# A change to a kernel

A Trainium2 kernel in Tile. Each change is traced through the code before it is run; then its result is given, and at the end why.

## The inputs

From the reference program:

~~~python
kernel_name = 'mk_xattn_ffn_d1_seqx_r4_6fd75a'
~~~

The reference program's inputs, by name, type and shape:

~~~text
x: float32 [1, 2048, 256]
ctx_1024: float32 [1, 1601, 256]
mask_BxS2_bk0: bool [1, 1601]
L0_xattn_ln_x_g: float32 [256]
L0_xattn_ln_x_b: float32 [256]
L0_xattn_ln_l_g: float32 [256]
L0_xattn_ln_l_b: float32 [256]
L0_xattn_q_gamma: float32 [64]
L0_xattn_k_gamma: float32 [64]
L0_xattn_W_q: float32 [256, 256]
L0_xattn_W_kv: float32 [256, 512]
L0_xattn_W_out: float32 [256, 256]
L0_xattn_b_out: float32 [256]
L0_ffn_w1: float32 [1024, 256]
L0_ffn_conv_w: float32 [1024, 1, 3]
L0_ffn_conv_b: float32 [1024]
L0_ffn_w2: float32 [256, 1024]
~~~

## The kernel

This version passes the check below. Parts that the changes do not touch are left out, as marked.

~~~python
import math
from contextlib import ExitStack
import concourse.bass as bass
import concourse.tile as tile
from concourse import mybir
from concourse.bass import ts
from concourse.masks import make_identity
from concourse._compat import with_exitstack
F32 = mybir.dt.float32
BF16 = mybir.dt.bfloat16
I32 = mybir.dt.int32
U8 = mybir.dt.uint8
AF = mybir.ActivationFunctionType
ALU = mybir.AluOpType
AX = mybir.AxisListType
PSUM = bass.MemoryType.PSUM
P = 128
FMAX = 3.4028234663852886e38
MAGIC = 12582912.0
LN_EPS = 1e-5
LAG = 30.0
RMS_EPS = 1e-8
QUANT_EPS = 1e-5
# ... lines 24 to 46 left out
):
    nc = tc.nc
    _, NL, D = x.shape
    NX = latent_ctx.shape[1]
    DH = q_gamma.shape[0]
    H = D // DH
    NPAIR = H * DH // P
    ND = D // P
    HID = w1.shape[0]
    NH = HID // P
    NQB = NL // P
    G = 256
    QPG = G // P
    NG = NL // G
    QW = 512
    NU = NL // QW
    NSUB = QW // P
# ... lines 64 to 66 left out
    out_t = out.rearrange("o (n p) d -> p (o n) d", p=P)
    NCB = (NX + P - 1) // P
    NLB = NL // P
    NKB = NCB + NLB
    NK = NKB * P
    const = ctx.enter_context(tc.tile_pool(name="const", bufs=1))
    sm = ctx.enter_context(tc.tile_pool(name="sm", bufs=4))
    ident = const.tile([P, P], F32, name="ident")
    make_identity(nc, ident)
    ones = const.tile([P, P], F32, name="ones")
    nc.gpsimd.memset(ones, 1.0)
    ones16 = const.tile([P, P], BF16, name="ones16")
    nc.vector.memset(ones16, 1.0)
    neg_half = const.tile([P, 2 * H], F32, name="neg_half")
    nc.gpsimd.memset(neg_half, -0.5)
    def inverse_root(x, floor, op, rows, shape, gpsimd=nc.gpsimd):
        gpsimd.tensor_scalar(x, x, floor, None, op)
        e = neg_half[:rows, : shape[-1]] if len(shape) == 1 else neg_half[
            :rows, : shape[0] * shape[1]
        ].rearrange("p (a b) -> p a b", a=shape[0])
        gpsimd.tensor_tensor(x, x, e, ALU.pow)
    wo_sb = const.tile([P, ND, D], F32, name="wo_sb")
    bo_sb = const.tile([P, D], F32, name="bo_sb")
    w1T = const.tile([P, ND, HID], BF16, name="w1T")
    w2T = const.tile([P, NH, D], BF16, name="w2T")
    cw_sb = const.tile([P, NH, 3], F32, name="cw_sb")
    cb_sb = const.tile([P, NH], F32, name="cb_sb")
    w_mean = const.tile([P, 2], F32, name="w_mean")
    maskc = const.tile([P, NCB], F32, name="maskc")
    OFF = 16
    xq_all = const.tile([P, ND, NL + 2 * OFF], BF16, name="xq_all")
    units1 = const.tile([P, NQB], F32, name="units1")
    for edge in (OFF - 1, OFF + NL):
        nc.gpsimd.memset(xq_all[:, :, edge : edge + 1], 0.0)
    q_un = [const.tile([P, NPAIR * QW], F32, name=f"q_un{g}") for g in range(NU)]
    qT = [t.rearrange("p (j q) -> p j q", j=NPAIR) for t in q_un]
    x1 = [q_un[qb // NSUB].rearrange("p (s d) -> p s d", d=D)[:, qb % NSUB, :] for qb in range(NQB)]
    NC = QW // 32
    sel = const.tile([P, NC], F32, name="sel")
# ... lines 106 to 108 left out
    second = const.tile([P, 1], F32, name="second")
# ... lines 110 to 112 left out
    att = ExitStack()
    keys = att.enter_context(tc.tile_pool(name="keys", bufs=1))
    kT = keys.tile([P, NPAIR, NK], F32, name="kT")
    v_sb = keys.tile([P, NKB, D], F32, name="v_sb")
# ... lines 117 to 119 left out
    mxp = att.enter_context(tc.tile_pool(name="mxp", bufs=1 if behind is None else 2))
    ps_1 = ctx.enter_context(tc.tile_pool(name="ps_1", bufs=1, space=PSUM))
    ps_b = att.enter_context(tc.tile_pool(name="ps_b", bufs=3, space=PSUM))
    ps_o = att.enter_context(tc.tile_pool(name="ps_o", bufs=1, space=PSUM))
    def big(name):
        return ps_b.tile([P, 2, 512], F32, tag="big", name=name)
    def bank(name, shape, dtype=F32):
        return ps_1.tile(shape, dtype, tag="bank", name=name)
    def halves(hh):
        return slice(hh * DH, (hh + 1) * DH)
    class InOrder:
        def __init__(self, engine):
            self.engine = engine
        def __getattr__(self, name):
            def call(*args, **kwargs):
                return tc.keep_in_program_order(getattr(self.engine, name)(*args, **kwargs))
            return call
    tensor, vector = InOrder(nc.tensor), InOrder(nc.vector)
    scalar, gpsimd = InOrder(nc.scalar), InOrder(nc.gpsimd)
    units = [(g, pr) for g in range(NU) for pr in range(NPAIR)]
    looked = [NCB] if behind is not None else [*range(NCB, NKB), *range(NCB)]
    NLK = len(looked)
    mxs = {}
    if behind is not None:
        lag = const.tile([P, len(units) * NKB], F32, name="lag")
    def raw_scores(u, j, st, start=True, tensor=tensor):
        g, pr = units[u]
        for hh in range(2):
            tensor.matmul(
                st[:, hh, :], kT[halves(hh), pr, ts(j, P)], qT[g][halves(hh), pr, :],
                start=start, stop=True,
            )
    def look(u, n, free=False):
        j = looked[n]
        if n == 0:
            mxs[u] = mxp.tile([P, 2, NC, NLK], F32, tag="mxs", name="mxs")
        st = big("sa")
        raw_scores(u, j, st, tensor=nc.tensor if free else tensor)
        if j < NCB:
            sg = mxp.tile([P, 2, QW], F32, tag="sg", name="sg")
            (nc.scalar if free else scalar).activation(
                sg, st, AF.Identity, bias=maskc[:, j : j + 1]
            )
            st = sg
        (nc.vector if free else vector).tensor_reduce(
            mxs[u][:, :, :, n], st.rearrange("p h (c i) -> p h c i", i=32), AX.X, ALU.max,
            apply_transpose=True,
        )
    shifts = {}
    def column_maxima(u, vector=vector):
        m1 = sm.tile([P, 2 * NC], F32, tag="m1", name="m1", bufs=2)
        vector.tensor_reduce(
            m1, mxs.pop(u).rearrange("p h c j -> p (h c) j"), AX.X, ALU.max
        )
        m4 = sm.tile([P, 4, 2 * NC], F32, tag="m4", name="m4", bufs=2)
        vector.tensor_copy(m4, m1.unsqueeze(1).to_broadcast([P, 4, 2 * NC]))
        return m4
    def transpose_maxima(m4, tensor=tensor):
        tp = bank("tpm", [P, 2, P])
        tensor.transpose(tp[:, 0, :], m4.rearrange("p a b -> p (a b)"), ident)
        return tp
    def row_maxima(tp, vector=vector):
        nm = sm.tile([P, 32], F32, tag="nm", name="nm", bufs=2)
        hi = sm.tile([P, 32], BF16, tag="hi", name="hi", bufs=2)
        for dst in (hi, nm):
            vector.tensor_reduce(
                dst, tp[:, 0, :].rearrange("p (a i) -> p i a", a=4), AX.X, ALU.max,
                negate=True,
            )
        return tp, nm, hi
    def place_maxima(u, tp, nm, hi, vector=vector):
        val = tp[:, 1, :32]
        vector.scalar_tensor_tensor(val, hi, second, nm, ALU.mult, ALU.add)
        rows = sm.tile([P, NC, 32], BF16, tag="rows", name="rows", bufs=2)
        vector.tensor_tensor(
            rows, val.unsqueeze(1).to_broadcast([P, NC, 32]),
            sel.unsqueeze(2).to_broadcast([P, NC, 32]), ALU.mult,
        )
        shifts[u] = rows.rearrange("p c i -> p (c i)")
    with tc.tile_pool(name="pro", bufs=1, side="right") as pro, tc.tile_pool(
        name="pw", bufs=2, side="right"
    ) as pw:
# ... lines 202 to 208 left out
        def load(i):
            latent, t0, nb, rows = groups[i]
            t = pw.tile([P, 4, D], F32, tag="tok", name="tok", bufs=8)
# ... lines 212 to 221 left out
        def column(name, src):
            t = pro.tile([P, ND], F32, name=name)
            nc.scalar.dma_start(t, src.rearrange("(c p) -> p c", p=P))
            return t
        def head_column(name, src):
            t = pro.tile([P, 1], F32, name=name)
            for i in range(P // DH):
                nc.scalar.dma_start(t[i * DH : (i + 1) * DH, :], src.rearrange("(d o) -> d o", o=1))
            return t
        lg, lb = column("lg", ln_l_g), column("lb", ln_l_b)
        wkv_sb = pro.tile([P, ND, 2 * D], F32, name="wkv_sb")
        nc.scalar.dma_start(wkv_sb, w_kv.rearrange("(c p) o -> p c o", p=P))
        wq_sb = pro.tile([P, ND, D], F32, name="wq_sb")
# ... lines 235 to 237 left out
        mask8c = pro.tile([P, NCB], U8, name="mask8c")
# ... lines 239 to 249 left out
        def normalize(i):
            latent, _, nb, rows = groups[i]
            t = toks[i]
            st = pw.tile([P, 4, 6], F32, tag="st", name="st")
            mv = pw.tile([P, 4, 2], F32, tag="mv", name="mv")
            rs = pw.tile([P, 4], F32, tag="rs", name="rs")
            for b in range(nb):
                nc.vector.bn_stats(st[:rows, b, :], t[:rows, b, :])
                nc.vector.bn_aggr(mv[:rows, b, :], st[:rows, b, :])
            r, v = rs[:rows, :nb], mv[:rows, :nb, 1]
            if latent:
                nc.vector.tensor_scalar(r, v, 1.0 + LN_EPS, None, ALU.mult)
                inverse_root(r, LN_EPS * LN_EPS, ALU.add, rows, (nb,))
            else:
                nc.vector.tensor_copy(r, v)
                inverse_root(r, LN_EPS, ALU.add, rows, (nb,))
            for b in range(nb):
                nc.vector.tensor_scalar(
                    t[:rows, b, :], t[:rows, b, :], mv[:rows, b, 0:1], rs[:rows, b : b + 1],
                    ALU.subtract, ALU.mult,
                )
        feats = {}
        def to_features(i):
            latent, _, nb, rows = groups[i]
            g, b_ = (lg, lb) if latent else (xg, xb)
            n = nb * rows
            t = toks.pop(i)
            feats[i] = pw.tile([P, ND, 512], F32, tag="feat", name="feat")
            tp = big("tp")
            for c in range(ND):
                for b in range(nb):
                    nc.tensor.transpose(
                        tp[:, c, b * rows : (b + 1) * rows], t[:rows, b, ts(c, P)],
                        ident[:rows, :rows],
                    )
                nc.scalar.activation(
                    feats[i][:, c, :n], tp[:, c, :n], AF.Identity,
                    bias=b_[:, c : c + 1], scale=g[:, c : c + 1],
                )
        later = []
        def head_norm(src, nb, rows, gamma, dst, then):
            raw = pw.tile([P, 2, D], F32, tag="raw", name="raw", bufs=4)
            sq = pw.tile([P, 2, D], F32, tag="sq", name="sq")
            ss = pw.tile([P, 2, H], F32, tag="ss", name="ss", bufs=4)
# ... lines 294 to 301 left out
            def finish():
                nn = pw.tile([P, 2, D], F32, tag="nn", name="nn")
# ... lines 304 to 308 left out
                tp = ps_o.tile([P, NPAIR, 2 * P], F32, tag="ot", name="tph")
# ... lines 310 to 318 left out
        def project_kv(j, nb, rows, feat, c0):
# ... lines 320 to 330 left out
            )
        def project_q(qb, feat, c0):
            qp = bank("qp", [P, 2, D])
            for b in range(2):
                for c in range(ND):
                    nc.tensor.matmul(
                        qp[:, b, :], feat[:, c, c0 + b * P : c0 + (b + 1) * P], wq_sb[:, c, :],
                        start=(c == 0), stop=(c == ND - 1),
                    )
            g, s = divmod(qb, NSUB)
            head_norm(qp, 2, P, qg, qT[g][:, :, s * P : (s + 2) * P], lambda: None)
# ... lines 342 to 352 left out
        def fetch_weights():
            for i, w in enumerate((w1, w2)):
                src = w.rearrange("(k a p) d -> p k a d", p=P, k=2)
                for k in range(2):
                    t = pro.tile([P, 4 * D], F32, name=f"w_sb{i}{k}")
                    nc.sync.dma_start(t.rearrange("p (a d) -> p a d", d=w.shape[1]), src[:, k])
                    w_parts[i].append(t)
        def weight_steps(i):
            part = pro.tile([P, 2], F32, name=f"part{i}")
            wr = pro.tile([P, 1], F32, name=f"wr{i}")
            wi = pro.tile([P, NH * D], BF16, name=f"wi{i}")
            wm = w_mean[:, i : i + 1]
            for k, f in enumerate(w_parts[i]):
                nc.vector.tensor_reduce(
                    part[:, k : k + 1], f, AX.X, ALU.add, apply_absolute_value=True
                )
            yield
            tot = bank("tot", [P, 1])
            for k in range(2):
                nc.tensor.matmul(tot, ones, part[:, k : k + 1], start=(k == 0), stop=(k == 1))
            nc.vector.tensor_scalar(wm, tot, 1.0 / (D * HID), QUANT_EPS, ALU.mult, ALU.max)
            nc.vector.reciprocal(wr, wm)
            yield
            for k, f in enumerate(w_parts[i]):
                nc.vector.tensor_scalar(f, f, wr, MAGIC, ALU.mult, ALU.add)
                nc.vector.tensor_scalar(f, f, MAGIC + 1.0, MAGIC - 1.0, ALU.min, ALU.max)
                nc.vector.tensor_scalar(wi[:, ts(k, 4 * D)], f, -MAGIC, None, ALU.add)
                yield
            w3 = wi.rearrange("p (a d) -> p a d", d=(w1, w2)[i].shape[1])
            for k in range(ND):
                for n in range(NH):
                    if i == 0:
                        nc.sync.dma_start(w1T[:, k, ts(n, P)], w3[:, n, ts(k, P)], transpose=True)
                    else:
                        nc.sync.dma_start(w2T[:, n, ts(k, P)], w3[:, k, ts(n, P)], transpose=True)
            yield
        def first_maxima():
            for n in range(NLK):
                look(0, n, free=True)
            mx = transpose_maxima(column_maxima(0, nc.vector), nc.tensor)
            place_maxima(0, *row_maxima(mx, nc.vector), nc.vector)
        weight_work = [step for i in range(2) for step in [weight_steps(i)] * 5]
        normalize(0)
        nc.vector.tensor_scalar(qg, qg, DH ** -0.5, None, ALU.mult)
        to_features(0)
        normalize(1)
# ... lines 399 to 418 left out
        for step in weight_work:
# ... lines 420 to 423 left out
    FRONT, MID, END, LATE = range(4)
    def at(k, call, when):
        plan.setdefault((k, when), []).append(call)
    def quant_scales(amax, n, vector=nc.vector):
        vector.tensor_scalar(amax, amax, QUANT_EPS, None, ALU.max)
        sc = sm.tile([P, QPG], F32, tag="qsc", name="qsc")
        vector.reciprocal(sc[:, :n], amax)
        vector.tensor_scalar(sc[:, :n], sc[:, :n], 127.0, None, ALU.mult)
        return sc
    def product_units(amax, i):
        vector.tensor_scalar(amax, amax, w_mean[:, i : i + 1], 1.0 / 127.0, ALU.mult, ALU.mult)
    def as_rows(cols, n):
        cm = sm.tile([P, QPG, P], F32, tag="cm", name="cm", bufs=2)
        for i in range(n):
            gpsimd.tensor_scalar(cm[:, i, :], ones, cols[:, i : i + 1], None, ALU.mult)
        return cm
    def repeat_rows(tp, cm):
        for i in range(QPG):
            tensor.transpose(tp[:, i, :], cm[:, i, :], ident)
    wk = ctx.enter_context(tc.tile_pool(name="wk", bufs=1, side="right"))
    ptp = ctx.enter_context(
        tc.tile_pool(name="ptp", bufs=4 if behind is None else 6, side="right")
    )
    acp = ctx.enter_context(tc.tile_pool(name="acp", bufs=2, side="right"))
    with att:
        def scores(u, j):
            st = big("st")
            rows = shifts[u]
            for hh in range(2):
                tensor.matmul(
                    st[:, hh, :], ones16[halves(hh), :], rows[halves(hh), :],
                    start=True, stop=False,
                )
            raw_scores(u, j, st, start=False)
            return st
        def exponential(u, j, st):
            pt = ptp.tile([P, 2, QW], F32, tag="pt", name="pt")
            i = u * NKB + j
            scalar.activation(
                pt, st, AF.Exp, bias=maskc[:, j : j + 1] if j < NCB else 0.0,
                accum_out=None if behind is None else lag[:, i : i + 1],
            )
            return pt
        def attend(u, j, pt, ot, first, last):
            g, pr = units[u]
            for hh in range(2):
                h = 2 * pr + hh
                tensor.matmul(
                    ot[halves(hh), :], v_sb[:, j, h * DH : (h + 1) * DH], pt[:, hh, :],
                    start=first, stop=last,
                )
        def add_dma(dst, src, first=False):
            if first:
                gpsimd.dma_start(dst, src)
            else:
                gpsimd.dma_start(dst, src, accum_op=ALU.add)
        def add_up(b, n, pt, sums):
            if n != 1:
                add_dma(sums[(b + n // 2) % 2], pt, b < 2)
        def add_up_vector(b, pt, sums):
            if b == 0:
                vector.tensor_copy(sums[2], pt)
            else:
                vector.tensor_tensor(sums[2], sums[2], pt, ALU.add)
        def finish_unit(k, sums, dst, end):
            box = {}
            acc, acd, acv = sums
            def denominators():
                box["dn"] = bank("dn", [P, QW])
                terms = [acv, acc, acd] if end else [acc]
                for n, term in enumerate(terms):
                    for hh in range(2):
                        tensor.matmul(
                            box["dn"][halves(hh), :], ones[:, :DH], term[:, hh, :],
                            start=(n == 0), stop=(n == len(terms) - 1),
                        )
            def divide():
                vector.reciprocal(box["dn"], box["dn"])
                vector.tensor_tensor(dst, dst, box["dn"], ALU.mult)
            if not end:
                at(k + 1, lambda: add_dma(acd, acv), FRONT)
                at(k + 3, lambda: add_dma(acc, acd), FRONT)
            at(k if end else k + 5, denominators, MID)
            at(k if end else k + 5, divide, END)
        def finish_block(k, qb, oT, sub):
            box = {}
            def project_out():
                box["po"] = bank("po", [P, D])
                for c in range(ND):
                    tensor.matmul(
                        box["po"], oT[:, c, ts(sub, P)], wo_sb[:, c, :],
                        start=(c == 0), stop=(c == ND - 1),
                    )
            def residual():
                vector.tensor_tensor(x1[qb], box["po"], x1[qb], ALU.add)
                st = sm.tile([P, 6], F32, tag="st3", name="st3")
                box["mv"] = sm.tile([P, 2], F32, tag="mv3", name="mv3")
                vector.bn_stats(st, x1[qb])
                vector.bn_aggr(box["mv"], st)
            def inverse_deviation():
                inverse_root(box["mv"][:, 1:2], LN_EPS, ALU.add, P, (1,), gpsimd)
            def normalize():
                box["y"] = wk.tile([P, D], F32, tag="y", name="y")
                vector.tensor_scalar(
                    box["y"], x1[qb], box["mv"][:, 0:1], box["mv"][:, 1:2], ALU.subtract, ALU.mult
                )
                vector.tensor_reduce(
                    units1[:, qb : qb + 1], box["y"], AX.X, ALU.max, apply_absolute_value=True
                )
                box["sc"] = quant_scales(units1[:, qb : qb + 1], 1, vector)
            def quantize():
                vector.tensor_scalar(box["y"], box["y"], box["sc"][:, 0:1], None, ALU.mult)
                box["yq"] = wk.tile([P, D], BF16, tag="yq", name="yq")
                vector.tensor_scalar(box["yq"], box["y"], MAGIC, -MAGIC, ALU.add, ALU.add)
            def transpose():
                t0 = OFF + qb * P
                for c in range(ND):
                    tc.keep_in_program_order(nc.sync.dma_start(
                        xq_all[:, c, t0 : t0 + P], box["yq"][:, ts(c, P)], transpose=True
                    ))
            def unit_row():
                product_units(units1[:, qb : qb + 1], 0)
                box["cm"] = as_rows(units1[:, qb : qb + 1], 1)
            def unit_spread():
                tb = bank("tpu", [P, P])
                tensor.transpose(tb, box["cm"][:, 0, :], ident)
                scalar.copy(ib_all[:, 1 + qb * P : 1 + (qb + 1) * P], tb)
            def bias():
                gpsimd.tensor_tensor(x1[qb], x1[qb], bo_sb, ALU.add)
            for n, call in (
                (-1, bias), (0, project_out), (0, residual), (1, inverse_deviation), (2, normalize),
                (2, quantize), (2, transpose), (2, unit_row), (3, unit_spread),
            ):
                at(k + n, call, MID if call is project_out else END)
        fp = att.enter_context(tc.tile_pool(name="fp", bufs=2))
        ib_all = fp.tile([P, NL + 2], F32, name="ib_all", bufs=1)
        for edge in (0, NL + 1):
            nc.gpsimd.memset(ib_all[:, edge : edge + 1], 0.0)
        NP = NH // 2
        NC2 = NH // 2
        groups_ = [{} for _ in range(NG)]
        chunk = {}
        def hidden(s):
            g, c = s // NP, s % NP * 2
            ph = big("ph")
# ... lines 569 to 575 left out
        def dequantize(s):
            t0 = s // NP * G
            h = fp.tile([P, 2, G + 2], F32, tag="h", name="h")
            vector.tensor_tensor(
                h, chunk[s].pop("ph")[:, :, : G + 2],
                ib_all[:, t0 : t0 + G + 2].unsqueeze(1).to_broadcast([P, 2, G + 2]), ALU.mult,
            )
            chunk[s]["h"] = h
        def first_taps(s):
            c = s % NP * 2
            h = chunk[s]["h"]
            pre = fp.tile([P, 2, G], F32, tag="pre", name="pre", bufs=3)
            side = fp.tile([P, 3, G], F32, tag="side", name="side")
            chunk[s].update(pre=pre, side=side)
            for j in range(2):
                scalar.activation(
                    pre[:, j, :], h[:, j, 1 : G + 1], AF.Identity,
                    bias=cb_sb[:, c + j : c + j + 1], scale=cw_sb[:, c + j, 1:2],
                )
            scalar.activation(side[:, 0, :], h[:, 0, 0:G], AF.Copy, scale=cw_sb[:, c, 0:1])
        def second_taps(s):
            c = s % NP * 2
            h, side = chunk[s]["h"], chunk[s]["side"]
            scalar.activation(side[:, 1, :], h[:, 1, 0:G], AF.Copy, scale=cw_sb[:, c + 1, 0:1])
            scalar.activation(side[:, 2, :], h[:, 1, 2 : G + 2], AF.Copy, scale=cw_sb[:, c + 1, 2:3])
        def last_tap(s):
            c = s % NP * 2
            h, pre, side = chunk[s]["h"], chunk[s]["pre"], chunk[s]["side"]
            gpsimd.tensor_tensor(side[:, 1, :], side[:, 1, :], side[:, 2, :], ALU.add)
            vector.scalar_tensor_tensor(
                pre[:, 0, :], h[:, 0, 2 : G + 2], cw_sb[:, c, 2:3], pre[:, 0, :], ALU.mult, ALU.add
            )
            gpsimd.tensor_tensor(pre, pre, side[:, 0:2, :], ALU.add)
        def silu(s):
            g, c = s // NP, s % NP * 2
            if c % NC2 == 0:
                t = fp.tile([P, G, NC2], F32, tag="t", name="t", bufs=4)
                groups_[g].setdefault("t", []).append(t)
            t = groups_[g]["t"][-1][:, :, c % NC2 : c % NC2 + 2]
            scalar.activation(t.rearrange("p t c -> p c t"), chunk.pop(s)["pre"], AF.Silu)
        def magnitudes(g, i):
            b = groups_[g]
            m = fp.tile([P, G], F32, tag="m", name="m")
            vector.tensor_reduce(m, b["t"][i], AX.X, ALU.max, apply_absolute_value=True)
            if i:
                vector.tensor_tensor(m, m, b["m"], ALU.max)
            b["m"] = m
        def columns(g):
            b = groups_[g]
            b["tp"] = bank("tpa", [P, QPG, P])
            for i in range(QPG):
                tensor.transpose(b["tp"][:, i, :], b["m"][:, ts(i, P)], ident)
        def scales(g):
            b = groups_[g]
            b["unit"] = sm.tile([P, QPG], F32, tag="am2", name="am2")
            vector.tensor_reduce(b["unit"], b.pop("tp"), AX.X, ALU.max)
            sc = quant_scales(b["unit"], QPG, vector)
            b["cm"] = as_rows(sc, QPG)
            product_units(b["unit"], 1)
        def rounding(g):
            b = groups_[g]
            tb = bank("tpb", [P, QPG, P])
            repeat_rows(tb, b.pop("cm"))
            for t in b["t"]:
                vector.tensor_tensor(
                    t, t, tb.rearrange("p i t -> p (i t)").unsqueeze(2).to_broadcast([P, G, NC2]),
                    ALU.mult,
                )
            b["hq"] = fp.tile([P, G, NH], BF16, tag="hq", name="hq", bufs=1)
            for i, t in enumerate(b["t"]):
                vector.tensor_scalar(b["hq"][:, :, ts(i, NC2)], t, MAGIC, -MAGIC, ALU.add, ALU.add)
        def product(g, i):
            b = groups_[g]
            if i == 0:
                b["py"] = big("py")[:, :QPG, :D]
            for c in range(NH):
                tensor.matmul(
                    b["py"][:, i, :], b["hq"][:, ts(i, P), c], w2T[:, c, :],
                    start=(c == 0), stop=(c == NH - 1),
                )
        def residual_out(g):
            b = groups_[g]
            for i in range(QPG):
                qb = g * QPG + i
                res = fp.tile([P, D], F32, tag="res", name="res")
                vector.scalar_tensor_tensor(
                    res, b["py"][:, i, :], b["unit"][:, i : i + 1], x1[qb], ALU.mult, ALU.add
                )
                nc.sync.dma_start(out_t[:, qb, :], res)
        def feed_forward(g, k, pace):
            for n in range(NP):
                s, t = g * NP + n, k + n * pace
                for m, call in (
                    (-1, hidden), (0, dequantize), (0, first_taps), (1, second_taps), (1, last_tap),
                    (3, silu),
                ):
                    at(t + m, lambda call=call, s=s: call(s), LATE)
                if n % 2:
                    at(t + 4, lambda n=n: magnitudes(g, n // 2), LATE)
            t = k + (NP - 1) * pace
            for m, call in (
                (5, columns), (5, scales), (6, rounding), (7, lambda g: product(g, 0)),
                (8, lambda g: product(g, 1)), (9, residual_out),
            ):
                at(t + m, lambda call=call: call(g), LATE)
        assert NKB == 29 and NCB == 13
        beats = [[NCB + i, i] for i in range(NCB)] + [list(range(2 * NCB, NKB))]
        NB = len(beats)
        AHEAD = NCB - 3 if NLK > 1 else 1
        pts = {}
        def unit_beat(k):
            u, b = divmod(k, NB)
            return (u, b, beats[b]) if u < len(units) else (u, b, [])
        for j in beats[0]:
            pts[0, j] = exponential(0, j, scores(0, j))
        for g, k in enumerate((43, 67, 75, 95, 103, 118, 126, 134)):
            feed_forward(g, k, 2)
        oT = mx = ot = sums = None
        for k in range(len(units) * NB):
            u, b, blocks = unit_beat(k)
# ... lines 696 to 698 left out
            if b == 0:
                if pr == 0:
                    oT = wk.tile([P, NPAIR, QW], F32, tag="oT", name="oT", bufs=2)
                ot = ps_o.tile([P, QW], F32, tag="ot", name="ot")
                sums = [
                    acp.tile([P, 2, QW], F32, tag=t, name=t) for t in ("acc", "acd", "acv")
                ]
            for call in plan.pop((k, FRONT), []):
                call()
            for n, j in enumerate(blocks):
                add_up(b, n, pts[u, j], sums)
            for j in following:
                pts[v, j] = exponential(v, j, scores(v, j))
            if ahead:
                for n in range(NLK):
# ... lines 714 to 719 left out
            for n, j in enumerate(blocks):
                attend(u, j, pts[u, j], ot, (b, n) == (0, 0), (b, n) == (NB - 1, 2))
            if b == NB - 1:
                vector.tensor_copy(oT[:, pr, :], ot)
            for call in plan.pop((k, END), []):
                call()
            add_up_vector(b, pts[u, blocks[1]], sums)
            for j in blocks:
                del pts[u, j]
            if ahead and b == AHEAD + 1:
                place_maxima(u + 1, *row_maxima(transpose_maxima(mx)))
            if b == NB - 1:
                finish_unit(k + 1, sums, oT[:, pr, :], not ahead)
                if pr == NPAIR - 1:
                    nc.sync.dma_start(
                        q_un[g].rearrange("p (s d) -> p s d", d=D), x_t[:, ts(g, NSUB), :]
                    )
                    for sub in range(NSUB):
                        finish_block(
                            k + 8 + 2 * sub if ahead else k + 2 + sub, g * NSUB + sub, oT, sub
                        )
            for call in plan.pop((k, LATE), []):
                call()
        while plan:
# ... lines 744 to 747 left out
    if behind is not None:
        worst = sm.tile([P, 1], F32, tag="worst", name="worst")
        nc.vector.tensor_reduce(worst, lag, AX.X, ALU.max)
        nc.vector.tensor_scalar(worst, worst, math.exp(LAG), None, ALU.is_gt)
        many = bank("many", [P, 1])
        nc.tensor.matmul(many, ones, worst, start=True, stop=True)
        nc.vector.tensor_copy(behind, many)
@with_exitstack
def kernel_body(ctx: ExitStack, tc: tile.TileContext, *args: bass.AP):
    flags = ctx.enter_context(tc.tile_pool(name="flags", bufs=1))
    behind = flags.tile([P, 1], I32, name="behind")
    layer(tc, *args, behind)
    count = tc.nc.values_load(behind[0:1, 0:1], min_val=0, max_val=P)
    with tc.If(count > 0):
        layer(tc, *args, None)
_INS = [
# ... lines 764 to 768 left out
_OUTS = [((1, 2048, 256), 'float32')]
def kernel(**inputs):
# ... lines 771 to 777 left out
    for name in _INS:
        a = _np.ascontiguousarray(inputs[name])
        arrays[f"in_{name}_dram"] = a
        args.append(nc.dram_tensor(f"in_{name}_dram", a.shape, _mybir.dt.from_np(a.dtype), kind="ExternalInput").ap())
    for i, (shape, dtype) in enumerate(_OUTS):
        dt = _mybir.dt.from_np(_np.dtype(dtype))
        args.append(nc.dram_tensor(f"out_{i}_dram", shape, dt, kind="ExternalOutput").ap())
# ... lines 785 to 790 left out
~~~

## The check

Each version is built for the chip and then run in the instruction-level simulator with its race detector on. The run must end, and the outputs must be finite and agree with the reference within bounds. A version can fail by a data race, a semaphore race, a deadlock, NaN or inf, wrong values, a read of memory that it has not written, or a refusal by the build. The simulator fills memory that was never written with NaN and refuses most reads of bytes that still belong to an earlier tile. Tile gives a tile its slot at its first write; tiles of one tag take their slots in the order in which the code first writes them, while other ready work may be reordered; a deadlock over slots is found when the kernel is built.

## Change 1, to the kernel above

~~~diff
--- before.py
+++ after.py
@@ -73,6 +73,8 @@
     sm = ctx.enter_context(tc.tile_pool(name="sm", bufs=4))
     ident = const.tile([P, P], F32, name="ident")
     make_identity(nc, ident)
+    ident16 = const.tile([P, P], BF16, name="ident16")
+    nc.vector.tensor_copy(ident16, ident)
     ones = const.tile([P, P], F32, name="ones")
     nc.gpsimd.memset(ones, 1.0)
     ones16 = const.tile([P, P], BF16, name="ones16")
@@ -93,7 +95,7 @@
     cb_sb = const.tile([P, NH], F32, name="cb_sb")
     w_mean = const.tile([P, 2], F32, name="w_mean")
     maskc = const.tile([P, NCB], F32, name="maskc")
-    OFF = 16
+    OFF = 1
     xq_all = const.tile([P, ND, NL + 2 * OFF], BF16, name="xq_all")
     units1 = const.tile([P, NQB], F32, name="units1")
     for edge in (OFF - 1, OFF + NL):
@@ -141,7 +143,7 @@
     NLK = len(looked)
     mxs = {}
     if behind is not None:
-        lag = const.tile([P, len(units) * NKB], F32, name="lag")
+        near = const.tile([P, len(units)], F32, name="near")
     def raw_scores(u, j, st, start=True, tensor=tensor):
         g, pr = units[u]
         for hh in range(2):
@@ -151,10 +153,16 @@
             )
     def look(u, n, free=False):
         j = looked[n]
+        st = big("sa")
+        raw_scores(u, j, st, tensor=nc.tensor if free else tensor)
+        if behind is not None:
+            mxs[u] = mxp.tile([P, 1], F32, tag="mxs", name="mxs")
+            (nc.vector if free else vector).tensor_reduce(
+                mxs[u], st.rearrange("p h q -> p (h q)"), AX.X, ALU.max
+            )
+            return
         if n == 0:
             mxs[u] = mxp.tile([P, 2, NC, NLK], F32, tag="mxs", name="mxs")
-        st = big("sa")
-        raw_scores(u, j, st, tensor=nc.tensor if free else tensor)
         if j < NCB:
             sg = mxp.tile([P, 2, QW], F32, tag="sg", name="sg")
             (nc.scalar if free else scalar).activation(
@@ -167,6 +175,10 @@
         )
     shifts = {}
     def column_maxima(u, vector=vector):
+        if behind is not None:
+            m = sm.tile([P, P], F32, tag="m4", name="m4", bufs=2)
+            vector.tensor_copy(m, mxs.pop(u).to_broadcast([P, P]))
+            return m
         m1 = sm.tile([P, 2 * NC], F32, tag="m1", name="m1", bufs=2)
         vector.tensor_reduce(
             m1, mxs.pop(u).rearrange("p h c j -> p (h c) j"), AX.X, ALU.max
@@ -176,9 +188,15 @@
         return m4
     def transpose_maxima(m4, tensor=tensor):
         tp = bank("tpm", [P, 2, P])
-        tensor.transpose(tp[:, 0, :], m4.rearrange("p a b -> p (a b)"), ident)
+        tensor.transpose(
+            tp[:, 0, :], m4 if behind is not None else m4.rearrange("p a b -> p (a b)"), ident
+        )
         return tp
     def row_maxima(tp, vector=vector):
+        if behind is not None:
+            nm = sm.tile([P, 1], F32, tag="nm", name="nm", bufs=2)
+            vector.tensor_reduce(nm, tp[:, 0, :], AX.X, ALU.max, negate=True)
+            return tp, nm, None
         nm = sm.tile([P, 32], F32, tag="nm", name="nm", bufs=2)
         hi = sm.tile([P, 32], BF16, tag="hi", name="hi", bufs=2)
         for dst in (hi, nm):
@@ -188,6 +206,12 @@
             )
         return tp, nm, hi
     def place_maxima(u, tp, nm, hi, vector=vector):
+        if behind is not None:
+            bias = sm.tile([P, NCB + 1], F32, tag="bias", name="bias", bufs=2)
+            vector.tensor_scalar(bias[:, :NCB], maskc, nm, None, ALU.add)
+            vector.tensor_copy(bias[:, NCB:], nm)
+            shifts[u] = bias
+            return
         val = tp[:, 1, :32]
         vector.scalar_tensor_tensor(val, hi, second, nm, ALU.mult, ALU.add)
         rows = sm.tile([P, NC, 32], BF16, tag="rows", name="rows", bufs=2)
@@ -380,18 +404,22 @@
                 yield
             w3 = wi.rearrange("p (a d) -> p a d", d=(w1, w2)[i].shape[1])
             for k in range(ND):
+                tp = bank("tpw", [P, NH, P], BF16)
                 for n in range(NH):
-                    if i == 0:
-                        nc.sync.dma_start(w1T[:, k, ts(n, P)], w3[:, n, ts(k, P)], transpose=True)
-                    else:
-                        nc.sync.dma_start(w2T[:, n, ts(k, P)], w3[:, k, ts(n, P)], transpose=True)
-            yield
+                    nc.tensor.transpose(
+                        tp[:, n, :], w3[:, n, ts(k, P)] if i == 0 else w3[:, k, ts(n, P)], ident16
+                    )
+                if i == 0:
+                    nc.vector.tensor_copy(w1T[:, k, :], tp.rearrange("p n r -> p (n r)"))
+                else:
+                    nc.vector.tensor_copy(w2T[:, :, ts(k, P)], tp)
+                yield
         def first_maxima():
             for n in range(NLK):
                 look(0, n, free=True)
             mx = transpose_maxima(column_maxima(0, nc.vector), nc.tensor)
             place_maxima(0, *row_maxima(mx, nc.vector), nc.vector)
-        weight_work = [step for i in range(2) for step in [weight_steps(i)] * 5]
+        weight_work = [step for i in range(2) for step in [weight_steps(i)] * 6]
         normalize(0)
         nc.vector.tensor_scalar(qg, qg, DH ** -0.5, None, ALU.mult)
         to_features(0)
@@ -441,13 +469,14 @@
         for i in range(QPG):
             tensor.transpose(tp[:, i, :], cm[:, i, :], ident)
     wk = ctx.enter_context(tc.tile_pool(name="wk", bufs=1, side="right"))
-    ptp = ctx.enter_context(
-        tc.tile_pool(name="ptp", bufs=4 if behind is None else 6, side="right")
-    )
+    ptp = ctx.enter_context(tc.tile_pool(name="ptp", bufs=6, side="right"))
     acp = ctx.enter_context(tc.tile_pool(name="acp", bufs=2, side="right"))
     with att:
         def scores(u, j):
             st = big("st")
+            if behind is not None:
+                raw_scores(u, j, st)
+                return st
             rows = shifts[u]
             for hh in range(2):
                 tensor.matmul(
@@ -458,11 +487,12 @@
             return st
         def exponential(u, j, st):
             pt = ptp.tile([P, 2, QW], F32, tag="pt", name="pt")
-            i = u * NKB + j
-            scalar.activation(
-                pt, st, AF.Exp, bias=maskc[:, j : j + 1] if j < NCB else 0.0,
-                accum_out=None if behind is None else lag[:, i : i + 1],
-            )
+            if behind is not None:
+                i = min(j, NCB)
+                bias = shifts[u][:, i : i + 1]
+            else:
+                bias = maskc[:, j : j + 1] if j < NCB else 0.0
+            scalar.activation(pt, st, AF.Exp, bias=bias)
             return pt
         def attend(u, j, pt, ot, first, last):
             g, pr = units[u]
@@ -472,39 +502,50 @@
                     ot[halves(hh), :], v_sb[:, j, h * DH : (h + 1) * DH], pt[:, hh, :],
                     start=first, stop=last,
                 )
-        def add_dma(dst, src, first=False):
+        def add_dma(dst, src, first):
             if first:
                 gpsimd.dma_start(dst, src)
             else:
                 gpsimd.dma_start(dst, src, accum_op=ALU.add)
-        def add_up(b, n, pt, sums):
-            if n != 1:
-                add_dma(sums[(b + n // 2) % 2], pt, b < 2)
-        def add_up_vector(b, pt, sums):
-            if b == 0:
-                vector.tensor_copy(sums[2], pt)
+        def add_up(u, b, n, pt, sums):
+            acc, acd, acv = sums
+            if (n == 0 or (n == 1 and b % 2)) and (u < len(units) - 1 or b < NB - 3):
+                i = 3 * (b // 2) + b % 2 + n
+                add_dma(sums[i % 2], pt, i < 2)
+            elif b == 0 and n == 1:
+                vector.tensor_copy(acv, pt)
             else:
-                vector.tensor_tensor(sums[2], sums[2], pt, ALU.add)
-        def finish_unit(k, sums, dst, end):
+                vector.tensor_tensor(acv, acv, pt, ALU.add)
+        def finish_unit(k, u, sums, dst):
             box = {}
             acc, acd, acv = sums
+            end = u == len(units) - 1
+            def join(part):
+                vector.tensor_tensor(acv, acv, part, ALU.add)
             def denominators():
                 box["dn"] = bank("dn", [P, QW])
-                terms = [acv, acc, acd] if end else [acc]
-                for n, term in enumerate(terms):
-                    for hh in range(2):
-                        tensor.matmul(
-                            box["dn"][halves(hh), :], ones[:, :DH], term[:, hh, :],
-                            start=(n == 0), stop=(n == len(terms) - 1),
-                        )
+                for hh in range(2):
+                    tensor.matmul(
+                        box["dn"][halves(hh), :], ones[:, :DH], acv[:, hh, :],
+                        start=True, stop=True,
+                    )
             def divide():
-                vector.reciprocal(box["dn"], box["dn"])
-                vector.tensor_tensor(dst, dst, box["dn"], ALU.mult)
-            if not end:
-                at(k + 1, lambda: add_dma(acd, acv), FRONT)
-                at(k + 3, lambda: add_dma(acc, acd), FRONT)
-            at(k if end else k + 5, denominators, MID)
-            at(k if end else k + 5, divide, END)
+                r = box["r"] = wk.tile([P, QW], F32, tag="r", name="r")
+                vector.reciprocal(r, box["dn"])
+                vector.tensor_tensor(dst, dst, r, ALU.mult)
+            def compare():
+                within = wk.tile([P, QW], BF16, tag="within", name="within")
+                vector.tensor_scalar(within, box["r"], math.exp(LAG), None, ALU.is_le)
+                vector.scalar_tensor_tensor(
+                    within, box["r"], math.exp(-LAG), within, ALU.is_ge, ALU.mult
+                )
+                vector.tensor_reduce(near[:, u : u + 1], within, AX.X, ALU.min)
+            at(k - 2 if end else k + 1, lambda: join(acc), FRONT)
+            at(k - 1 if end else k + 2, lambda: join(acd), FRONT)
+            at(k if end else k + 2, denominators, MID)
+            at(k if end else k + 2, divide, END)
+            if behind is not None:
+                at(k + 5 if end else k + 3, compare, END)
         def finish_block(k, qb, oT, sub):
             box = {}
             def project_out():
@@ -533,14 +574,16 @@
                 box["sc"] = quant_scales(units1[:, qb : qb + 1], 1, vector)
             def quantize():
                 vector.tensor_scalar(box["y"], box["y"], box["sc"][:, 0:1], None, ALU.mult)
-                box["yq"] = wk.tile([P, D], BF16, tag="yq", name="yq")
+                box["yq"] = wk.tile([P, D], BF16, tag="yq", name="yq", bufs=2)
                 vector.tensor_scalar(box["yq"], box["y"], MAGIC, -MAGIC, ALU.add, ALU.add)
             def transpose():
                 t0 = OFF + qb * P
+                tp = bank("tpy", [P, ND, P], BF16)
                 for c in range(ND):
-                    tc.keep_in_program_order(nc.sync.dma_start(
-                        xq_all[:, c, t0 : t0 + P], box["yq"][:, ts(c, P)], transpose=True
-                    ))
+                    tensor.transpose(tp[:, c, :], box["yq"][:, ts(c, P)], ident16)
+                scalar.copy(xq_all[:, :, t0 : t0 + P], tp)
+            def bias():
+                gpsimd.tensor_tensor(x1[qb], x1[qb], bo_sb, ALU.add)
             def unit_row():
                 product_units(units1[:, qb : qb + 1], 0)
                 box["cm"] = as_rows(units1[:, qb : qb + 1], 1)
@@ -548,14 +591,12 @@
                 tb = bank("tpu", [P, P])
                 tensor.transpose(tb, box["cm"][:, 0, :], ident)
                 scalar.copy(ib_all[:, 1 + qb * P : 1 + (qb + 1) * P], tb)
-            def bias():
-                gpsimd.tensor_tensor(x1[qb], x1[qb], bo_sb, ALU.add)
             for n, call in (
                 (-1, bias), (0, project_out), (0, residual), (1, inverse_deviation), (2, normalize),
-                (2, quantize), (2, transpose), (2, unit_row), (3, unit_spread),
+                (2, quantize), (2, unit_row), (2, transpose), (3, unit_spread),
             ):
                 at(k + n, call, MID if call is project_out else END)
-        fp = att.enter_context(tc.tile_pool(name="fp", bufs=2))
+        fp = att.enter_context(tc.tile_pool(name="fp", bufs=1 if behind is None else 2))
         ib_all = fp.tile([P, NL + 2], F32, name="ib_all", bufs=1)
         for edge in (0, NL + 1):
             nc.gpsimd.memset(ib_all[:, edge : edge + 1], 0.0)
@@ -575,29 +616,28 @@
             chunk[s] = {"ph": ph}
         def dequantize(s):
             t0 = s // NP * G
-            h = fp.tile([P, 2, G + 2], F32, tag="h", name="h")
+            h = fp.tile([P, 2, G + 2], F32, tag="h", name="h", bufs=2)
             vector.tensor_tensor(
                 h, chunk[s].pop("ph")[:, :, : G + 2],
                 ib_all[:, t0 : t0 + G + 2].unsqueeze(1).to_broadcast([P, 2, G + 2]), ALU.mult,
             )
             chunk[s]["h"] = h
-        def first_taps(s):
+        def taps(s):
             c = s % NP * 2
             h = chunk[s]["h"]
             pre = fp.tile([P, 2, G], F32, tag="pre", name="pre", bufs=3)
             side = fp.tile([P, 3, G], F32, tag="side", name="side")
             chunk[s].update(pre=pre, side=side)
+            for n, j, tap in ((1, 1, 0), (2, 1, 2), (0, 0, 0)):
+                scalar.activation(
+                    side[:, n, :], h[:, j, tap : G + tap], AF.Copy,
+                    scale=cw_sb[:, c + j, tap : tap + 1],
+                )
             for j in range(2):
-                scalar.activation(
-                    pre[:, j, :], h[:, j, 1 : G + 1], AF.Identity,
-                    bias=cb_sb[:, c + j : c + j + 1], scale=cw_sb[:, c + j, 1:2],
-                )
-            scalar.activation(side[:, 0, :], h[:, 0, 0:G], AF.Copy, scale=cw_sb[:, c, 0:1])
-        def second_taps(s):
-            c = s % NP * 2
-            h, side = chunk[s]["h"], chunk[s]["side"]
-            scalar.activation(side[:, 1, :], h[:, 1, 0:G], AF.Copy, scale=cw_sb[:, c + 1, 0:1])
-            scalar.activation(side[:, 2, :], h[:, 1, 2 : G + 2], AF.Copy, scale=cw_sb[:, c + 1, 2:3])
+                vector.tensor_scalar(
+                    pre[:, j, :], h[:, j, 1 : G + 1], cw_sb[:, c + j, 1:2], cb_sb[:, c + j : c + j + 1],
+                    ALU.mult, ALU.add,
+                )
         def last_tap(s):
             c = s % NP * 2
             h, pre, side = chunk[s]["h"], chunk[s]["pre"], chunk[s]["side"]
@@ -609,13 +649,13 @@
         def silu(s):
             g, c = s // NP, s % NP * 2
             if c % NC2 == 0:
-                t = fp.tile([P, G, NC2], F32, tag="t", name="t", bufs=4)
+                t = fp.tile([P, G, NC2], F32, tag="t", name="t", bufs=3)
                 groups_[g].setdefault("t", []).append(t)
             t = groups_[g]["t"][-1][:, :, c % NC2 : c % NC2 + 2]
             scalar.activation(t.rearrange("p t c -> p c t"), chunk.pop(s)["pre"], AF.Silu)
         def magnitudes(g, i):
             b = groups_[g]
-            m = fp.tile([P, G], F32, tag="m", name="m")
+            m = fp.tile([P, G], F32, tag="m", name="m", bufs=2)
             vector.tensor_reduce(m, b["t"][i], AX.X, ALU.max, apply_absolute_value=True)
             if i:
                 vector.tensor_tensor(m, m, b["m"], ALU.max)
@@ -632,64 +672,61 @@
             sc = quant_scales(b["unit"], QPG, vector)
             b["cm"] = as_rows(sc, QPG)
             product_units(b["unit"], 1)
-        def rounding(g):
+        def scales_spread(g):
+            tb = bank("tpb", [P, QPG, P])
+            repeat_rows(tb, groups_[g].pop("cm"))
+            groups_[g]["tb"] = fp.tile([P, G], F32, tag="tb", name="tb")
+            scalar.copy(groups_[g]["tb"], tb.rearrange("p i t -> p (i t)"))
+        def rounding(g, i):
             b = groups_[g]
-            tb = bank("tpb", [P, QPG, P])
-            repeat_rows(tb, b.pop("cm"))
-            for t in b["t"]:
-                vector.tensor_tensor(
-                    t, t, tb.rearrange("p i t -> p (i t)").unsqueeze(2).to_broadcast([P, G, NC2]),
-                    ALU.mult,
-                )
-            b["hq"] = fp.tile([P, G, NH], BF16, tag="hq", name="hq", bufs=1)
-            for i, t in enumerate(b["t"]):
-                vector.tensor_scalar(b["hq"][:, :, ts(i, NC2)], t, MAGIC, -MAGIC, ALU.add, ALU.add)
+            t = b["t"][i]
+            vector.tensor_tensor(
+                t, t, b["tb"].unsqueeze(2).to_broadcast([P, G, NC2]), ALU.mult
+            )
+            if i == 0:
+                b["hq"] = fp.tile([P, G, NH], BF16, tag="hq", name="hq", bufs=1)
+            vector.tensor_scalar(b["hq"][:, :, ts(i, NC2)], t, MAGIC, -MAGIC, ALU.add, ALU.add)
         def product(g, i):
             b = groups_[g]
-            if i == 0:
-                b["py"] = big("py")[:, :QPG, :D]
+            py = big("py")[:, 0, :D]
             for c in range(NH):
                 tensor.matmul(
-                    b["py"][:, i, :], b["hq"][:, ts(i, P), c], w2T[:, c, :],
-                    start=(c == 0), stop=(c == NH - 1),
-                )
-        def residual_out(g):
-            b = groups_[g]
-            for i in range(QPG):
-                qb = g * QPG + i
-                res = fp.tile([P, D], F32, tag="res", name="res")
-                vector.scalar_tensor_tensor(
-                    res, b["py"][:, i, :], b["unit"][:, i : i + 1], x1[qb], ALU.mult, ALU.add
-                )
-                nc.sync.dma_start(out_t[:, qb, :], res)
+                    py, b["hq"][:, ts(i, P), c], w2T[:, c, :], start=(c == 0), stop=(c == NH - 1)
+                )
+            qb = g * QPG + i
+            res = fp.tile([P, D], F32, tag="res", name="res")
+            vector.scalar_tensor_tensor(
+                res, py, b["unit"][:, i : i + 1], x1[qb], ALU.mult, ALU.add
+            )
+            nc.sync.dma_start(out_t[:, qb, :], res)
         def feed_forward(g, k, pace):
             for n in range(NP):
                 s, t = g * NP + n, k + n * pace
                 for m, call in (
-                    (-1, hidden), (0, dequantize), (0, first_taps), (1, second_taps), (1, last_tap),
-                    (3, silu),
+                    (-1, hidden), (-1, dequantize), (0, taps), (1, last_tap), (1 + pace, silu),
                 ):
                     at(t + m, lambda call=call, s=s: call(s), LATE)
                 if n % 2:
-                    at(t + 4, lambda n=n: magnitudes(g, n // 2), LATE)
-            t = k + (NP - 1) * pace
+                    at(t + 2 + pace, lambda n=n: magnitudes(g, n // 2), LATE)
+            t = k + (NP - 1) * pace + pace
             for m, call in (
-                (5, columns), (5, scales), (6, rounding), (7, lambda g: product(g, 0)),
-                (8, lambda g: product(g, 1)), (9, residual_out),
+                (3, columns), (3, scales), (4, scales_spread), (4, lambda g: rounding(g, 0)),
+                (5, lambda g: rounding(g, 1)), (6, lambda g: product(g, 0)),
+                (6, lambda g: product(g, 1)),
             ):
                 at(t + m, lambda call=call: call(g), LATE)
-        assert NKB == 29 and NCB == 13
-        beats = [[NCB + i, i] for i in range(NCB)] + [list(range(2 * NCB, NKB))]
+        blocks_ = [*range(NCB, NCB + 4), *range(NCB), *range(NCB + 4, NKB)]
+        beats = [blocks_[i : i + 3] for i in range(0, NKB, 3)]
         NB = len(beats)
-        AHEAD = NCB - 3 if NLK > 1 else 1
+        AHEAD = NB - 4 if NLK > 1 else 1
         pts = {}
         def unit_beat(k):
             u, b = divmod(k, NB)
             return (u, b, beats[b]) if u < len(units) else (u, b, [])
         for j in beats[0]:
             pts[0, j] = exponential(0, j, scores(0, j))
-        for g, k in enumerate((43, 67, 75, 95, 103, 118, 126, 134)):
-            feed_forward(g, k, 2)
+        for g, k in enumerate((30, 48, 56, 68, 76, 86, 90, 94)):
+            feed_forward(g, k, 2 if g < 5 else 1)
         oT = mx = ot = sums = None
         for k in range(len(units) * NB):
             u, b, blocks = unit_beat(k)
@@ -701,12 +738,14 @@
                     oT = wk.tile([P, NPAIR, QW], F32, tag="oT", name="oT", bufs=2)
                 ot = ps_o.tile([P, QW], F32, tag="ot", name="ot")
                 sums = [
-                    acp.tile([P, 2, QW], F32, tag=t, name=t) for t in ("acc", "acd", "acv")
+                    acp.tile([P, 2, QW], F32, tag=t[:2], name=t, bufs=b_)
+                    for t, b_ in (("acc", 3), ("acd", 3), ("vec", 2))
                 ]
+                finish_unit(k + NB, u, sums, oT[:, pr, :])
             for call in plan.pop((k, FRONT), []):
                 call()
             for n, j in enumerate(blocks):
-                add_up(b, n, pts[u, j], sums)
+                add_up(u, b, n, pts[u, j], sums)
             for j in following:
                 pts[v, j] = exponential(v, j, scores(v, j))
             if ahead:
@@ -718,25 +757,21 @@
             for call in plan.pop((k, MID), []):
                 call()
             for n, j in enumerate(blocks):
-                attend(u, j, pts[u, j], ot, (b, n) == (0, 0), (b, n) == (NB - 1, 2))
+                attend(u, j, pts.pop((u, j)), ot, (b, n) == (0, 0), (b, n) == (NB - 1, len(blocks) - 1))
             if b == NB - 1:
                 vector.tensor_copy(oT[:, pr, :], ot)
             for call in plan.pop((k, END), []):
                 call()
-            add_up_vector(b, pts[u, blocks[1]], sums)
-            for j in blocks:
-                del pts[u, j]
             if ahead and b == AHEAD + 1:
                 place_maxima(u + 1, *row_maxima(transpose_maxima(mx)))
             if b == NB - 1:
-                finish_unit(k + 1, sums, oT[:, pr, :], not ahead)
                 if pr == NPAIR - 1:
                     nc.sync.dma_start(
                         q_un[g].rearrange("p (s d) -> p s d", d=D), x_t[:, ts(g, NSUB), :]
                     )
                     for sub in range(NSUB):
                         finish_block(
-                            k + 8 + 2 * sub if ahead else k + 2 + sub, g * NSUB + sub, oT, sub
+                            k + (5 if ahead else 2) + sub, g * NSUB + sub, oT, sub
                         )
             for call in plan.pop((k, LATE), []):
                 call()
@@ -747,8 +782,8 @@
                     call()
     if behind is not None:
         worst = sm.tile([P, 1], F32, tag="worst", name="worst")
-        nc.vector.tensor_reduce(worst, lag, AX.X, ALU.max)
-        nc.vector.tensor_scalar(worst, worst, math.exp(LAG), None, ALU.is_gt)
+        nc.vector.tensor_reduce(worst, near, AX.X, ALU.min)
+        nc.vector.tensor_scalar(worst, worst, 0.5, None, ALU.is_lt)
         many = bank("many", [P, 1])
         nc.tensor.matmul(many, ones, worst, start=True, stop=True)
         nc.vector.tensor_copy(behind, many)
~~~

### Trace

1. Hunks in order.
 - New `ident16` (bf16) in `const`; `OFF` 16→1; `lag` becomes `near` [P, 8].
 - `look`, `column_maxima`, `row_maxima` and `place_maxima` gain a branch for the first layer: one maximum per unit, then a `bias` tile [P, NCB+1].
 - Weight transposes move from DMA to TensorE through bank `tpw`; six generator steps instead of five.
 - `ptp` has 6 slots in both layers. Denominator sums: tag `ac` (3 slots), tag `ve` (2), joined on VectorE. `compare` writes `near`.
 - `transpose` of `yq` goes through bank `tpy`. The convolution taps, `tb`, `rounding` and `product` are re-cut. `fp` has one default slot in the fallback.
 - Beats hold three blocks; NB = 10, 80 beats; new feed-forward starts.

2. Shift path: who writes `bias`? `first_maxima` looks at block 13, reduces `st` (1024 fp32 over two banks, a VectorE read) to [P,1], broadcasts it to [P,P] and transposes it. Every partition then holds all 128 maxima, and `negate=True` gives the minus-maximum in `nm`. `bias[:, :NCB]` is `maskc + nm` and column 13 is `nm`; `i = min(j, NCB)` selects inside 14 columns. A mask near -FMAX plus a modest shift does not overflow. The lines that write `maskc` are left out; no verdict rests on guessing them. Two `bias` slots: unit u+2's is written at beat 2 of unit u+1, after unit u's last exponential. All bytes have a writer.

3. Weight transposes. `tp` [P, 8, 128] bf16 is 2048 bytes, one bank. `w3[:, n, ts(k, P)]` is [128,128] bf16 with `ident16` in bf16 and a bf16 output. The Trainium skill says that transposes write the input dtype and that 2-byte elements land in pairs; offsets here are multiples of 256 bytes, so each pair is an aligned word. Yields: 1 + 1 + 2 + 2 = 6, matching `* 6`. For w2, `w2T[:, :, ts(k, P)]` is [P,8,128], as `tp` is. Each bank is evacuated within its own step.

4. Beats: 29 blocks make nine triples and one pair. `attend` starts at (0,0) and stops at (9, 1), `len(blocks) - 1`. Current plus following tiles are at most 6, equal to `ptp`'s slots.

5. Sums. At b=0, n=0: i=0, `acc` first. b=0, n=1: copy to `acv`; n=2: add. b=1: i=1, `acd` first, then i=2, `acc`. Middle b=5: i=7 to `acd`, 8 to `acc`. b=9: i=13, 14. Every block goes to exactly one sum. In the last unit b≥7 goes wholly to VectorE, while `join(acc)` runs at beat 8 and `join(acd)` at 9, after the last DMA at b=6. Then `denominators` at 80.

6. Can tag `ac` starve? Units u and u+1 need u.acc, u.acd, u+1.acc, then u+1.acd at b=1. `join(acc)` of u sits at FRONT of that same beat, before `add_up`. u.acd is freed at b=2, well before u+2.acc. The accumulating DMAs overlap nothing unordered, since Tile tracks each as a write of its tile.

7. Does the feed-forward read rows not yet written? `transpose` of block qb (outer group g) is at 20g+26+sub END, `unit_spread` at 20g+27+sub END. Group 0 needs qb 0–2: ib by 29 END; `hidden` and `dequantize` at 29 LATE. Group 1 needs qb 4: 47 END, read at 47 LATE. Group 3 needs qb 8: 67 END, read 67 LATE. Last outer group: blocks start at 81+sub, so qb 12 is ready at 84 and group 5 reads at 85; qb 14 at 86, read at 89; qb 15 at 87, read at 93. The margins are zero beats in places, but END precedes LATE. `hidden`'s index is left out; the edges with OFF=1 are columns 0 and 2049 of 2050.

8. Slots of `t` (3). Groups 5 and 6, pace 1: group 5's t0 at 88, t1 at 90, freed by `rounding` at 94 and 95. Group 6's t0 at 92 takes group 4's t1, freed at 89; its t1 at 94 needs group 5's t0, and `rounding(5, 0)` was put into that LATE list earlier. Group 7's t0 at 96 follows 95; its t1 at 98 follows `rounding(6, 0)` by insertion. Groups 1 and 2: t1 at 63 after 60. No cycle.

9. The single-slot tags of the fallback: `side` is written at t and last read at t+1; with pace 1 the next `taps` is at t+1, inserted after `last_tap`. `h` (2): `dequantize(s+2)` at t+1 also follows `last_tap(s)`. `pre` (3): freed at t+2. `tb` and `hq`: next group at least four beats later, both consumed within two.

10. The one-slot PSUM tag `bank`. At last+7, `po` of sub 2 is written in MID, and END runs `tpy` of sub 0 before sub 2's `residual`, which frees `po`. Is that a deadlock? TensorE's `tpy` waits for VectorE's `residual`. On VectorE the instructions ahead of it are sub 0's normalize, quantize and `product_units`; none reads `tpy`. At last+8, `tpu` (sub 0) and `tpy` (sub 1) wait the same way for sub 3's residual, behind normalize and quantize of sub 1. `yq` has two slots and `cm` has its second, so neither waits for the held bank. The wait is one-way. `dn` is at last+3 and `divide` the same beat, clear of `po` from last+5.

11. `cm` with group 2's `scales` at 67: sub 0's is freed by its spread in 67 END, sub 1's in 68 END before sub 2's is written. No shortage.

12. Guard. `r` lives from `divide` to `compare`, next written ten beats later. `within` is 0 or 1 in bf16, reduced by min, no accumulation. All eight columns of `near` are written, the last at 85, before the final reduce. Out-of-range denominators turn `count` positive and run the fallback.

13. Arithmetic of the taps: `side` 1 + 2 and 0, `pre` from centre tap and bias, as before. `py` uses one bank of a `big` tile, evacuated at once.

14. Space in the fallback: +8192 (`pt`), −4096 (`ac`/`ve`), −4096 (`t`), −3072 (`side`), −1024 (`res`), +1024 (`tb`), +2048 (`r`), +512 (`yq`), +256 (`ident16`), −120 (`xq_all`): about −400 bytes. The first layer shrinks more. The prologue peak cannot be formed; its growth there is about 136 bytes.

15. The lines that spread 29 looks over `AHEAD` = 6 beats are left out, so the fallback's spread is not shown. Nothing printed fails. The riskiest new access is `tpy` claiming the bank ahead of `residual`, closed because VectorE's path to `residual` needs nothing from it; next is `dequantize` at 47 and 67, closed by END before LATE. The forecast is a pass, with leftover risk in slots and space.

Verdict before the run: it passes the check (chance of passing: 75 in 100).

### Result

The version passed the check.

## Why change 1 passed

A near version deadlocked:

~~~text
DeadlockException: Deadlock detected!
Tile m_7727 (needed by I-7728, InstTensorReduce from kernel.py::137) is waiting for a slot of tag 'm' (without tag= or offset=, a tile's tag is its name) of pool 'fp' (bufs=1); all of that tag's slots are held by m_7587.
Tile sa_7772 (needed by I-7773, InstMatmult from kernel.py::137) is waiting for a slot of tag 'big' of pool 'ps_b' (bufs=3); all of that tag's slots are held by sa_7759, sa_7764, sa_7768.
If the tiles on a line above must be live at the same time, raise bufs= for their tag or give some of them another tag.
  line 822, in kernel: with _tile.TileContext(nc) as tc:
~~~

From that version to this one (the hunks that bear on the fault; 8 others are left out):

~~~diff
--- before.py
+++ after.py
@@ -658,5 +656,5 @@
         def magnitudes(g, i):
             b = groups_[g]
-            m = fp.tile([P, G], F32, tag="m", name="m")
+            m = fp.tile([P, G], F32, tag="m", name="m", bufs=2)
             vector.tensor_reduce(m, b["t"][i], AX.X, ALU.max, apply_absolute_value=True)
             if i:
~~~

The easiest place to break was the fallback layer, where `fp` now has `bufs=1 if behind is None else 2`, so each tag without its own count drops to one slot. `magnitudes` cannot live with one. With `i` = 1 it writes a new `m` by `tensor_reduce`, then reads the old tile in `vector.tensor_tensor(m, m, b["m"], ALU.max)`. The old tile is released only after that read, which comes after the new tile's first write, so both are live together.

The near version's `m = fp.tile([P, G], F32, tag="m", name="m")` had that shape. Its message says m_7727, needed by an InstTensorReduce, waits for tag 'm' (bufs=1) held by m_7587. The three held `sa` tiles are likely a consequence: their reductions on `vector`, kept in program order, stand behind the blocked one.

This version has `bufs=2` on that line. After the max, the old tile is free, and the surviving one lasts until `columns`. The closest groups fit: group 5's second `m` comes at beat 92 and `columns` at 93, while group 6's first comes at 94. The rule comes from the code's order and the message: a tag needs as many slots as its tiles live at once.

On a chip. No chip run of this version is shown, and a pass in the simulator leaves that open.

The trace in hindsight. The forecast was right, but the trace missed the risk that the near version's run exposes. Step 9 went through `side`, `h`, `pre`, `tb` and `hq`; no step examines `m`, and step 15 named `tpy` as riskiest.

Step 12 is false in "next written ten beats later" as a general count: unit 6's `divide` is at beat 72 and the last unit's at 80, eight beats. `compare` at 73 still precedes it.

The other recounted slots, beats and byte sums hold, including the groups' `t` turnover and the about −400 bytes. The build settles the doubts left in step 15 about slots and space, the left-out spread of the 29 looks included, and the run settles step 2's left-out `maskc` lines for the first layer. Nothing printed shows whether the checked inputs make `count` positive, so the values that the fallback computes stay open.

To carry over. When a pool's default `bufs` drops to one, check each tag that inherits it for a new tile that is written before the last read of its predecessor, as in a running maximum that allocates afresh.
